# Reordered PE, ACT and DVE work in a hand-synchronised GNN stack: start-up transposes, edge passes, first attention head, row layers and final layer

A Trainium2 kernel in raw Bass, reviewed for correctness before it was run.

## The reference

~~~python
import numpy as np
import jax
import jax.numpy as jnp
def _softmax(x, axis=-1):
    return jax.nn.softmax(x, axis=axis)
def _gelu(x):
    return jax.nn.gelu(x, approximate=True)
def _silu(x):
    return jax.nn.silu(x)
def _sigmoid(x):
    return jax.nn.sigmoid(x)
def _layernorm(x, axis=-1, eps=1e-05):
    m = jnp.mean(x, axis=axis, keepdims=True)
    v = jnp.var(x, axis=axis, keepdims=True)
    return (x - m) / jnp.sqrt(v + eps)
def _scatter_add(tgt, idx, src, axis=0):
    return tgt.at[idx].add(src)
def _segment_sum(src, seg, n):
    return jax.ops.segment_sum(src, seg, n)
kernel_name = 'mk_gnn_preln_d4_gnn_r8_b7fc9b'
def setup_inputs(seed: int=0):
    np.random.seed(seed)
    _w = jnp.asarray
    def _rec_inputs():
        import jax
        import jax.numpy as jnp
        _gk = jax.random.key(seed)
        x = -0.0005963 + 1.001 * jax.random.normal(jax.random.fold_in(_gk, 1), (384, 1024), jnp.float32)
        src = jax.random.randint(jax.random.fold_in(_gk, 2), (6144,), 0, 384, jnp.int32)
        dst = jnp.minimum((384 * jax.random.uniform(jax.random.fold_in(_gk, 3), (6144,)) ** 2.0).astype(jnp.int32), 3071)
        _o = jnp.argsort(dst, stable=True)
        src = src[_o]
        dst = dst[_o]
        edge_type_5 = jax.random.randint(jax.random.fold_in(_gk, 13), (6144,), 0, 5, jnp.int32)
        edge_weight = -0.000130211 + 0.031236 * jax.random.normal(jax.random.fold_in(_gk, 14), (6144,), jnp.float32)
        return (x, src, dst, edge_type_5, edge_weight)
    x, src, dst, edge_type_5, edge_weight = _rec_inputs()
    def _L0_gnn_setup():
        import jax, jax.numpy as jnp
        import numpy as np
        N = 384
        E = 12288
        IN_F = 1024
        OUT_F = 1024
        H = 16
        D = OUT_F // H
        NUM_ETYPES = 4
        def _build_mask(edge_index, edge_type, edge_type_weights, dtype):
            src, dst = (edge_index[0], edge_index[1])
            w = jax.nn.softplus(edge_type_weights)
            mask = jnp.full((N, N), -jnp.inf, dtype=dtype)
            mask = mask.at[src, dst].set(w[edge_type - 1])
            diag = jnp.diagonal(mask)
            idx = jnp.arange(N)
            mask = mask.at[idx, idx].set(jnp.where(jnp.isneginf(diag), w[3], diag))
            return mask
        key = jax.random.key(seed)
        ks = jax.random.split(key, 20)
        p = lambda k, shape: jax.random.normal(k, shape, dtype=jnp.float32) * 0.02
        return {'x': jax.random.normal(ks[0], (N, IN_F), dtype=jnp.float32), 'edge_index': jax.random.randint(ks[1], (2, E), 0, N), 'edge_type': jax.random.randint(ks[2], (E,), 1, NUM_ETYPES + 1), 'edge_type_weights': jnp.ones((NUM_ETYPES,), jnp.float32) + 0.1 * jax.random.normal(ks[3], (NUM_ETYPES,), dtype=jnp.float32), 'wq': p(ks[4], (OUT_F, IN_F)), 'bq': p(ks[5], (OUT_F,)), 'wk': p(ks[6], (OUT_F, IN_F)), 'bk': p(ks[7], (OUT_F,)), 'wv': p(ks[8], (OUT_F, IN_F)), 'bv': p(ks[9], (OUT_F,)), 'wiq': p(ks[10], (OUT_F, OUT_F)), 'biq': p(ks[11], (OUT_F,)), 'wik': p(ks[12], (OUT_F, OUT_F)), 'bik': p(ks[13], (OUT_F,)), 'wiv': p(ks[14], (OUT_F, OUT_F)), 'biv': p(ks[15], (OUT_F,)), 'wo': p(ks[16], (OUT_F, OUT_F)), 'bo': p(ks[17], (OUT_F,))}
    _L0_gnn_all = _L0_gnn_setup()
    _L0_gnn_in = {k: v for k, v in _L0_gnn_all.items() if k in ('edge_type_weights', 'wq', 'bq', 'wk', 'bk', 'wv', 'bv', 'wiq', 'biq', 'wik', 'bik', 'wiv', 'biv', 'wo', 'bo')}
    del _L0_gnn_all
    def _L1_gnn_setup():
        import jax, jax.numpy as jnp
        import numpy as np
        N_NODES = 2048
        HID_IN = 1024
        HID_MID = 1500
        N_EDGES = 16384
        def _gcn_conv(x, W, b, src, dst, inv_sqrt_deg, n_nodes):
            h = x @ W
            norm = inv_sqrt_deg[src] * inv_sqrt_deg[dst]
            msg = h[src] * norm[:, None]
            out = jax.ops.segment_sum(msg, dst, num_segments=n_nodes)
            return out + b
        key = jax.random.key(seed)
        k1, k2, k3, k4, k5, k6 = jax.random.split(key, 6)
        x = jax.random.normal(k1, (N_NODES, HID_IN), dtype=jnp.float32)
        edge_index = jax.random.randint(k2, (2, N_EDGES), 0, N_NODES, dtype=jnp.int64)
        W1 = jax.random.normal(k3, (HID_IN, HID_MID), dtype=jnp.float32) / np.sqrt(HID_IN)
        b1 = jnp.zeros((HID_MID,), dtype=jnp.float32)
        W2 = jax.random.normal(k4, (HID_MID, HID_IN), dtype=jnp.float32) / np.sqrt(HID_MID)
        b2 = jnp.zeros((HID_IN,), dtype=jnp.float32)
        return {'x': x, 'edge_index': edge_index, 'W1': W1, 'b1': b1, 'W2': W2, 'b2': b2}
    _L1_gnn_all = _L1_gnn_setup()
    _L1_gnn_in = {k: v for k, v in _L1_gnn_all.items() if k in ('W1', 'b1', 'W2', 'b2')}
    del _L1_gnn_all
    def _L2_gnn_setup():
        import jax, jax.numpy as jnp
        import numpy as np
        N_NODES = 3125
        N_EDGES = 50000
        D = 1024
        def _sage_layer(h, edge_src, edge_dst, deg_inv, W_self, W_neigh, b):
            msg = h[edge_src]
            agg = jax.ops.segment_sum(msg, edge_dst, num_segments=h.shape[0])
            mean = agg * deg_inv[:, None]
            return h @ W_self + mean @ W_neigh + b
        key = jax.random.key(seed)
        ks = jax.random.split(key, 8)
        s = 1.0 / np.sqrt(D)
        return {'x': jax.random.normal(ks[0], (N_NODES, D), dtype=jnp.float32), 'edge_src': jax.random.randint(ks[1], (N_EDGES,), 0, N_NODES, dtype=jnp.int32), 'edge_dst': jax.random.randint(ks[2], (N_EDGES,), 0, N_NODES, dtype=jnp.int32), 'W_self0': jax.random.normal(ks[3], (D, D), dtype=jnp.float32) * s, 'W_neigh0': jax.random.normal(ks[4], (D, D), dtype=jnp.float32) * s, 'b0': jnp.zeros((D,), dtype=jnp.float32), 'W_self1': jax.random.normal(ks[5], (D, D), dtype=jnp.float32) * s, 'W_neigh1': jax.random.normal(ks[6], (D, D), dtype=jnp.float32) * s, 'b1': jnp.zeros((D,), dtype=jnp.float32)}
    _L2_gnn_all = _L2_gnn_setup()
    _L2_gnn_in = {k: v for k, v in _L2_gnn_all.items() if k in ('W_self0', 'W_neigh0', 'b0', 'W_self1', 'W_neigh1', 'b1')}
    del _L2_gnn_all
    def _L3_gnn_setup():
        import jax, jax.numpy as jnp
        import numpy as np
        INDIM = 1024
        OUTDIM = 1024
        NNZ = 8192
        N = 6250
        key = jax.random.key(seed)
        k1, k2, k3, k4, k5 = jax.random.split(key, 5)
        x = jax.random.normal(k1, (N, INDIM), dtype=jnp.float32)
        stdv = np.sqrt(6.0 / (INDIM + OUTDIM))
        nnz_weight = jax.random.uniform(k2, (NNZ,), dtype=jnp.float32, minval=-stdv, maxval=stdv)
        bias = jax.random.normal(k3, (OUTDIM,), dtype=jnp.float32) * 0.02
        row = jax.random.randint(k4, (NNZ,), 0, OUTDIM, dtype=jnp.int64)
        col = jax.random.randint(k5, (NNZ,), 0, INDIM, dtype=jnp.int64)
        edge_index = jnp.stack([row, col])
        return {'x': x, 'nnz_weight': nnz_weight, 'bias': bias, 'edge_index': edge_index}
    _L3_gnn_all = _L3_gnn_setup()
    _L3_gnn_in = {k: v for k, v in _L3_gnn_all.items() if k in ('bias',)}
    del _L3_gnn_all
    return {'x': x, 'src': src, 'dst': dst, 'edge_type_5': edge_type_5, 'edge_weight': edge_weight, 'L0_gnn_edge_type_weights': _L0_gnn_in['edge_type_weights'], 'L0_gnn_wq': _L0_gnn_in['wq'], 'L0_gnn_bq': _L0_gnn_in['bq'], 'L0_gnn_wk': _L0_gnn_in['wk'], 'L0_gnn_bk': _L0_gnn_in['bk'], 'L0_gnn_wv': _L0_gnn_in['wv'], 'L0_gnn_bv': _L0_gnn_in['bv'], 'L0_gnn_wiq': _L0_gnn_in['wiq'], 'L0_gnn_biq': _L0_gnn_in['biq'], 'L0_gnn_wik': _L0_gnn_in['wik'], 'L0_gnn_bik': _L0_gnn_in['bik'], 'L0_gnn_wiv': _L0_gnn_in['wiv'], 'L0_gnn_biv': _L0_gnn_in['biv'], 'L0_gnn_wo': _L0_gnn_in['wo'], 'L0_gnn_bo': _L0_gnn_in['bo'], 'L1_gnn_W1': _L1_gnn_in['W1'], 'L1_gnn_b1': _L1_gnn_in['b1'], 'L1_gnn_W2': _L1_gnn_in['W2'], 'L1_gnn_b2': _L1_gnn_in['b2'], 'L2_gnn_W_self0': _L2_gnn_in['W_self0'], 'L2_gnn_W_neigh0': _L2_gnn_in['W_neigh0'], 'L2_gnn_b0': _L2_gnn_in['b0'], 'L2_gnn_W_self1': _L2_gnn_in['W_self1'], 'L2_gnn_W_neigh1': _L2_gnn_in['W_neigh1'], 'L2_gnn_b1': _L2_gnn_in['b1'], 'L3_gnn_bias': _L3_gnn_in['bias']}
def reference(x, src, dst, edge_type_5, edge_weight, L0_gnn_edge_type_weights, L0_gnn_wq, L0_gnn_bq, L0_gnn_wk, L0_gnn_bk, L0_gnn_wv, L0_gnn_bv, L0_gnn_wiq, L0_gnn_biq, L0_gnn_wik, L0_gnn_bik, L0_gnn_wiv, L0_gnn_biv, L0_gnn_wo, L0_gnn_bo, L1_gnn_W1, L1_gnn_b1, L1_gnn_W2, L1_gnn_b2, L2_gnn_W_self0, L2_gnn_W_neigh0, L2_gnn_b0, L2_gnn_W_self1, L2_gnn_W_neigh1, L2_gnn_b1, L3_gnn_bias):
    import jax
    import jax.numpy as jnp
    def _L0_gnn_ref(x, edge_index, edge_type, edge_type_weights, wq, bq, wk, bk, wv, bv, wiq, biq, wik, bik, wiv, biv, wo, bo):
        import jax, jax.numpy as jnp
        import numpy as np
        N = 384
        E = 12288
        IN_F = 1024
        OUT_F = 1024
        H = 16
        D = OUT_F // H
        NUM_ETYPES = 4
        def _build_mask(edge_index, edge_type, edge_type_weights, dtype):
            src, dst = (edge_index[0], edge_index[1])
            w = jax.nn.softplus(edge_type_weights)
            mask = jnp.full((N, N), -jnp.inf, dtype=dtype)
            mask = mask.at[src, dst].set(w[edge_type - 1])
            diag = jnp.diagonal(mask)
            idx = jnp.arange(N)
            mask = mask.at[idx, idx].set(jnp.where(jnp.isneginf(diag), w[3], diag))
            return mask
        q = x @ wq.T + bq
        k = x @ wk.T + bk
        v = x @ wv.T + bv
        q2 = (q @ wiq.T + biq).reshape(N, H, D).transpose(1, 0, 2)
        k2 = (k @ wik.T + bik).reshape(N, H, D).transpose(1, 0, 2)
        v2 = (v @ wiv.T + biv).reshape(N, H, D).transpose(1, 0, 2)
        mask = _build_mask(edge_index, edge_type, edge_type_weights, x.dtype)
        scale = 1.0 / np.sqrt(D).astype(np.float32)
        scores = jnp.einsum('hnd,hmd->hnm', q2, k2) * scale + mask[None]
        attn = jax.nn.softmax(scores, axis=-1)
        out = jnp.einsum('hnm,hmd->hnd', attn, v2)
        out = out.transpose(1, 0, 2).reshape(N, OUT_F)
        return out @ wo.T + bo
    def _L1_gnn_ref(x, edge_index, W1, b1, W2, b2):
        import jax, jax.numpy as jnp
        import numpy as np
        N_NODES = 2048
        HID_IN = 1024
        HID_MID = 1500
        N_EDGES = 16384
        def _gcn_conv(x, W, b, src, dst, inv_sqrt_deg, n_nodes):
            h = x @ W
            norm = inv_sqrt_deg[src] * inv_sqrt_deg[dst]
            msg = h[src] * norm[:, None]
            out = jax.ops.segment_sum(msg, dst, num_segments=n_nodes)
            return out + b
        n = x.shape[0]
        loops = jnp.arange(n, dtype=edge_index.dtype)
        src = jnp.concatenate([edge_index[0], loops])
        dst = jnp.concatenate([edge_index[1], loops])
        deg = jax.ops.segment_sum(jnp.ones_like(dst, dtype=x.dtype), dst, num_segments=n)
        inv_sqrt_deg = jnp.where(deg > 0, jax.lax.rsqrt(jnp.maximum(deg, 1.0)), 0.0)
        h = _gcn_conv(x, W1, b1, src, dst, inv_sqrt_deg, n)
        h = jax.nn.relu(h)
        out = _gcn_conv(h, W2, b2, src, dst, inv_sqrt_deg, n)
        return out
    def _L2_gnn_ref(x, edge_src, edge_dst, W_self0, W_neigh0, b0, W_self1, W_neigh1, b1):
        import jax, jax.numpy as jnp
        import numpy as np
        N_NODES = 3125
        N_EDGES = 50000
        D = 1024
        def _sage_layer(h, edge_src, edge_dst, deg_inv, W_self, W_neigh, b):
            msg = h[edge_src]
            agg = jax.ops.segment_sum(msg, edge_dst, num_segments=h.shape[0])
            mean = agg * deg_inv[:, None]
            return h @ W_self + mean @ W_neigh + b
        N = x.shape[0]
        deg = jax.ops.segment_sum(jnp.ones_like(edge_dst, dtype=x.dtype), edge_dst, num_segments=N)
        deg_inv = 1.0 / jnp.maximum(deg, 1.0)
        h = jax.nn.relu(_sage_layer(x, edge_src, edge_dst, deg_inv, W_self0, W_neigh0, b0))
        out = _sage_layer(h, edge_src, edge_dst, deg_inv, W_self1, W_neigh1, b1)
        return out
    def _L3_gnn_ref(x, nnz_weight, bias, edge_index):
        import jax, jax.numpy as jnp
        import numpy as np
        INDIM = 1024
        OUTDIM = 1024
        NNZ = 8192
        N = 6250
        row, col = (edge_index[0], edge_index[1])
        W = jnp.zeros((OUTDIM, INDIM), dtype=nnz_weight.dtype).at[row, col].add(nnz_weight)
        return x @ W.T + bias
    edge_index = jnp.stack([src, dst])
    h = jnp.maximum(_layernorm(x, axis=-1), 0.0)
    x = x + _L0_gnn_ref(h, edge_index, edge_type_5, L0_gnn_edge_type_weights, L0_gnn_wq, L0_gnn_bq, L0_gnn_wk, L0_gnn_bk, L0_gnn_wv, L0_gnn_bv, L0_gnn_wiq, L0_gnn_biq, L0_gnn_wik, L0_gnn_bik, L0_gnn_wiv, L0_gnn_biv, L0_gnn_wo, L0_gnn_bo)
    h = jnp.maximum(_layernorm(x, axis=-1), 0.0)
    x = x + _L1_gnn_ref(h, edge_index, L1_gnn_W1, L1_gnn_b1, L1_gnn_W2, L1_gnn_b2)
    h = jnp.maximum(_layernorm(x, axis=-1), 0.0)
    x = x + _L2_gnn_ref(h, src, dst, L2_gnn_W_self0, L2_gnn_W_neigh0, L2_gnn_b0, L2_gnn_W_self1, L2_gnn_W_neigh1, L2_gnn_b1)
    h = jnp.maximum(_layernorm(x, axis=-1), 0.0)
    x = x + _L3_gnn_ref(h, edge_weight, L3_gnn_bias, edge_index)
    return x
_drawn_inputs = setup_inputs
def setup_inputs(seed=0):
    import zlib
    import numpy as np
    out = dict(_drawn_inputs(seed))
    spreads = {'L1_gnn_b1': (0.0, 0.1),
     'L1_gnn_b2': (0.0, 0.1),
     'L2_gnn_b0': (0.0, 0.1),
     'L2_gnn_b1': (0.0, 0.1)}
    factors = {'L0_gnn_edge_type_weights': 64.0,
     'L0_gnn_wq': 8.0,
     'L0_gnn_bq': 8.0,
     'L0_gnn_wk': 8.0,
     'L0_gnn_bk': 64.0,
     'L0_gnn_bv': 7.538,
     'L0_gnn_wiq': 8.0,
     'L0_gnn_biq': 42.075,
     'L0_gnn_wik': 8.0,
     'L0_gnn_bik': 64.0,
     'L0_gnn_biv': 4.761,
     'L0_gnn_bo': 2.953,
     'L3_gnn_bias': 3.803}
    for name, (base, spread) in spreads.items():
        noise = np.random.default_rng([zlib.crc32(name.encode()), seed]).standard_normal(out[name].shape)
        drawn = base * np.exp(spread * noise) if base else spread * noise
        out[name] = jnp.asarray(drawn.astype(out[name].dtype))
    for name, factor in factors.items():
        out[name] = (out[name] * factor).astype(out[name].dtype)
    return out
~~~

## The kernel before

This version passed the check below.

Parts that the change does not touch are left out, as marked.

~~~python
from contextlib import ExitStack
import concourse.bass as bass
from concourse import mybir
ALU = mybir.AluOpType
ACT = mybir.ActivationFunctionType
F32 = mybir.dt.float32
F32R = mybir.dt.float32r
I32 = mybir.dt.int32
BF16 = mybir.dt.bfloat16
F16 = mybir.dt.float16
P = 128
BANK = 512
EPS = 1e-5
FAR = -3.0e37
ROUND = 12582912.0
ETYPES = 4
GROUP_BITS = 5
LOWEST = 6
def gnn_stack(nc, x, src, dst, etype, eweight, etw, wq, bq, wk, bk, wv, bv, wiq, biq, wik, bik, wiv, biv,
              wo, bo, w1, b1, w2, b2, wself0, wneigh0, sb0, wself1, wneigh1, sb1, b3, out):
    N, F = x.shape
    NT, KT = N // P, F // P
    E = src.shape[0]
    G = E // P
    MID = w1.shape[1]
    MT = -(-MID // P)
    LASTM = MID - (MT - 1) * P
    H = 16
    D = F // H
    SCALE = float(D) ** -0.5
    HALF = F // BANK
    SLOTS = 4
    AHEAD = 3
    assert G * GROUP_BITS + LOWEST < 254 and E % P == 0 and N == NT * P and D == 64 and KT == 8
    with ExitStack() as ctx:
        def sb(name, shape, dt=F32):
            return ctx.enter_context(nc.sbuf_tensor(name, shape, dt))
        def sem(name):
            return ctx.enter_context(nc.semaphore(name))
# ... lines 40 to 62 left out
        ROWS = dict(q=0, iq=8, k=16, ik=24, v=32, iv=40, mid=48, s0=48 + MT)
        NB = ROWS["s0"] + KT
# ... lines 65 to 83 left out
        ps = ctx.enter_context(nc.psum_tensor("ps", [P, 8, BANK], F32))
# ... lines 85 to 98 left out
        FILL_TILES = [[b[:, j * N:(j + 1) * N] for b in bufs for j in range(n)] + [spare[:, 0:N], spare[:, N:2 * N]]
# ... lines 100 to 125 left out
        LAYER_IN = [a_t, b_t, a_t, b_t, a_t, b_t, q2]
        LAYER_OUT = [b_t, q2, b_t, k2, b_t]
        BIAS_COL = [ROWS[r] for r in ("q", "iq", "k", "ik", "v")]
        CONSTS = 10
        PARTS = [(t, slice(c, c + BANK)) for c in range(0, F, BANK) for t in range(NT)]
        PAIR = 2 * P
        PAIRS = KT // 2
        TURN_BANKS = ((6, 7, 5), (5, 3, 7))
        NORM_ACT = (2, 1, 2, NT)
        FILL = 6
        G2 = G - 2 * FILL
        assert G % SLOTS == 0 and G2 % SLOTS == 0
        GU = BANK // P
        U_DUPS = G // GU
        BITS, COUNTS, WEIGHTS = (6, 7, 0), (1, 2, 3), (4, 5, 6)
        assert U_DUPS * GU == G and U_DUPS + 2 <= 2 * KT
        TURNED = [wq, wiq, wk, wik, wv, wiv, wo]
# ... lines 143 to 147 left out
        U_END = U_S1 + KT
# ... lines 149 to 236 left out
        def _(sp_):
# ... lines 238 to 246 left out
            for name, v in (("q", bq), ("iq", biq), ("k", bk), ("ik", bik), ("v", bv), ("iv", biv), ("s0", sb0)):
                eng.dma_start(bias_rows[ROWS[name]:ROWS[name] + KT, :], v.rearrange("(k p) -> k p", p=P)).then_inc(bias_in, 16)
            full = (MT - 1) * P
            eng.dma_start(bias_rows[ROWS["mid"]:ROWS["mid"] + MT - 1, :],
                          b1[0:full].rearrange("(k p) -> k p", p=P)).then_inc(bias_in, 16)
            r = ROWS["mid"] + MT - 1
            eng.dma_start(bias_rows[r:r + 1, 0:LASTM], b1[full:MID].rearrange("(a n) -> a n", a=1)).then_inc(bias_in, 16)
            for s in range(2, SLOTS):
                eng.dma_start(raw[:, s, :], TURNED[0][s * P:(s + 1) * P, :]).then_inc(landed[s], 16)
# ... lines 256 to 309 left out
        def _(eng):
            eng.memset(bias_rows[:, :], 0.0).then_inc(consts, 1)
            eng.iota(iota_i[:, 0:P], pattern=[[1, P]], base=0, channel_multiplier=-1).then_inc(consts, 1)
            eng.wait_ge(consts, 2)
            eng.tensor_scalar(ident[:, :], iota_i[:, 0:P], 0.0, None, ALU.is_equal).then_inc(consts, 1)
            eng.tensor_scalar(later[:, :], iota_i[:, 0:P], 0.0, None, ALU.is_gt).then_inc(consts, 1)
            eng.tensor_scalar(part[:, :], iota_i[:, 0:1], -1.0, 1.0, ALU.mult, ALU.mult).then_inc(consts, 1)
# ... lines 317 to 379 left out
            for t in range(NT):
                d = adj[:, t, t * P:(t + 1) * P]
                eng.tensor_tensor(d, as32(d), ident[:, :], ALU.add).then_inc(adj_ready, 1)
            eng.wait_ge(pv_up, H)
            fill_rows(0)
            add_row(1)
            eng.wait_ge(w_used, U_W2)
            fill_rows(1)
            eng.wait_ge(h_up, HALF * NT)
            for t in range(NT):
                d = adj[:, t, t * P:(t + 1) * P]
                eng.tensor_tensor(d, as32(d), ident[:, :], ALU.subtract).then_inc(adj_ready, 1)
            add_row(2)
            eng.wait_ge(brow_in, 16 * 4)
# ... lines 394 to 398 left out
        def _(eng):
            def hi_of_unit(u, s, slot_free=True):
                if isinstance(u, int) and u >= U_W1:
                    if slot_free:
                        eng.wait_ge(w_used, u - 3)
                    eng.wait_ge(landed[s], 16 * (u // SLOTS + 1))
                    d, r = unit_part(u, ring_hi), unit_part(u, raw)
                    eng.activation(d, r, ACT.Copy).then_inc(w_hi, 1)
                else:
                    eng.wait_ge(turned_up, u + 1)
                    tp = 2 * (s % 2)
# ... lines 410 to 436 left out
            hi_of_unit(1, 1)
            eng.wait_ge(turned_small, 1)
            eng.activation(bias[:, :], ps[:, 7, 0:NB], ACT.Copy).then_inc(small_read, 1)
            eng.wait_ge(turned_small, 2)
            eng.activation(idx[:, :, :], ps[:, 6, 0:5 * G].rearrange("p (a g) -> p a g", a=5), ACT.Copy)\
               .then_inc(small_read, 1)
# ... lines 443 to 448 left out
            def edges_out():
# ... lines 450 to 452 left out
                with eng.Fori(1, G2 // SLOTS) as i:
                    for s in range(SLOTS):
                        eng.wait_ge(hot_ready, i * SLOTS + (G + s + 1))
                        eng.wait_ge(hot_used, i * SLOTS + (G + s - 3))
                        weigh(i * SLOTS + s, s)
                eng.wait_ge(hot_used, G + G2)
                eng.activation(wedge[:, 1, :], ps[:, WEIGHTS[1], 0:N], ACT.Copy).then_inc(wedge_ready, 1)
            def isd_roots():
# ... lines 461 to 474 left out
            def v_out_hi(i, t):
                if t < NT - 1:
                    eng.wait_ge(v_up, i * (NT - 1) + t + 1)
                else:
                    eng.wait_ge(w_used, 5 * KT + 2 * i + 2)
                eng.activation(v_n[0][:, t, i * PAIR:(i + 1) * PAIR], pair_out(i, t), ACT.Copy).then_inc(v_hi, 1)
            def exps(h):
                for t in range(NT):
                    eng.wait_ge(nmx_ready, h + 1)
                    eng.activation(prob(h, t), prob(h, t), ACT.Exp, bias=stat(nmx, h, t),
                                   accum_out=stat(rs, h, t)).then_inc(exp_done, 1)
            def probs_hi(h, par):
                for j in range(NT):
                    eng.wait_ge(pt_up, h * NT + j + 1)
                    eng.activation(b_t[0][:, par * NT + j, :], ps[:, 3 + j, 0:N], ACT.Copy).then_inc(pt_hi, 1)
            def heads_hi(h, pair, par):
                r = slice(D * par, D * par + D)
                eng.wait_ge(pv_up, h + 1)
                b = ROWS["iv"] + pair
                eng.activation(q2[0][r, bass.ds(pair, 1), :], ps[r, 6 + par:7 + par, 0:N],
                               ACT.Identity, bias=bias[r, b:b + 1]).then_inc(o_hi, 1)
            for L in range(len(TURNED)):
                if L == 6:
                    probs_hi(0, 0)
                    for h in range(H):
                        if h:
                            heads_hi(h - 1, (h - 1) // 2, (h - 1) % 2)
                        if h + 1 < H:
                            probs_hi(h + 1, (h + 1) % 2)
                        if h + AHEAD < H:
                            exps(h + AHEAD)
                    heads_hi(H - 1, (H - 1) // 2, (H - 1) % 2)
                if L == 2:
                    edges_out()
                    softplus_steps()
                if L == 4:
                    isd_roots()
                if L < 5:
                    with eng.Fori(0, KT // SLOTS) as i:
                        for s in range(SLOTS):
                            hi_of_unit(i * SLOTS + (L * KT + s + 2), (s + 2) % SLOTS)
                            turned_out(L, i * SLOTS + (L * KT + s), i * SLOTS + s, s)
                else:
                    for i in range(PAIRS):
                        for j in range(2):
                            hi_of_unit(L * KT + 2 * i + 2 + j, (2 * i + 2 + j) % SLOTS)
                        if L == 5:
                            for t in range(NT):
                                v_out_hi(i, t)
                                if i == PAIRS - 1:
                                    exps(t)
            def relu_tile(n, o, u, dst, rows=P):
                eng.wait_ge(w_used, u + 1)
                if n >= SLOTS:
                    eng.wait_ge(m_lo, n - SLOTS + 1)
                b = ROWS["mid"] + o if n < MT else ROWS["s0"] + o
                t = tmp_t[0:rows, n % SLOTS, :]
                eng.activation(t, ps[0:rows, 4 + n % 2, 0:N], ACT.Relu, bias=bias[0:rows, b:b + 1]).then_inc(m_r, 1)
                eng.wait_ge(m_r, n + 1)
                eng.activation(dst[0][0:rows, o, :], t, ACT.Copy).then_inc(m_hi, 1)
            def aggregated_hi(n, dst):
                for k in range(KT):
                    eng.wait_ge(g_m, n + k + 1)
                    eng.activation(dst[0][:, k, :], tmp_t[:, k, :], ACT.Copy).then_inc(g_hi, 1)
            norms(1)
            norms_hi(1, b_n)
            aggregated_hi(0, a_t)
            for o in range(MT):
                relu_tile(o, o, U_W1 + o, m_t, P if o < MT - 1 else LASTM)
                hi_of_unit(U_W1 + o + 2, (o + 2) % SLOTS)
            for k in range(MT):
                hi_of_unit(U_W2 + k + 2, (k + 2) % SLOTS)
            def rows_hi(n, u_last, dst, scaled):
                for half in range(HALF):
                    for t in range(NT):
                        if half * NT + t < HALF * NT - 1:
                            eng.wait_ge(z_up, n + half * NT + t + 1)
                        else:
                            eng.wait_ge(w_used, u_last + 1)
                        d = dst[0][:, t, half * BANK:(half + 1) * BANK]
                        q = ps[:, 2 * t + half, :]
                        scale = col_isd[:, t:t + 1] if scaled else 1.0
                        eng.activation(d, q, ACT.Copy, scale=scale).then_inc(z_hi, 1)
            rows_hi(0, U_S0 - 1, b_n, True)
# ... lines 559 to 562 left out
            for o in range(KT):
                hi_of_unit(U_S0 + 2 * o + 2, (2 * o + 2) % SLOTS)
                relu_tile(MT + o, o, U_S0 + 2 * o + 1, k2)
                hi_of_unit(U_S0 + 2 * o + 3, (2 * o + 3) % SLOTS)
            eng.wait_ge(wedge_added, 2 * NT)
            for k in range(NT):
                eng.activation(b_t[0][:, k, :], wedge[:, k, :], ACT.Copy).then_inc(wedge_hi, 1)
            for k in range(KT):
                hi_of_unit(U_N1 + k + 2, (k + 2) % SLOTS)
            rows_hi(HALF * NT - 1, U_S1 - 1, c_n, False)
            for k in range(KT - 2):
# ... lines 574 to 584 left out
        def _(eng):
# ... lines 586 to 590 left out
            def lo_of_unit(u, s):
                eng.wait_ge(w_hi, u + 1)
                if isinstance(u, int) and u >= U_W1:
                    d, r, h = (unit_part(u, b) for b in (ring_lo, raw, ring_hi))
                    eng.tensor_tensor(d, r, as32(h), ALU.subtract).then_inc(w_lo, 1)
                else:
                    tp = 2 * (s % 2)
                    eng.tensor_tensor(ring_lo[:, s, :], ps[:, tp:tp + 2, :].rearrange("p b c -> p (b c)"),
# ... lines 599 to 622 left out
            def turn_lo(n, tiles, dst):
                banks = TURN_BANKS[n // KT]
                for k in range(tiles):
                    eng.wait_ge(t_hi, n + k + 1)
                    eng.scalar_tensor_tensor(dst[1][:, k, :], ps[:, banks[k % 3], 0:N], 0.0, as32(dst[0][:, k, :]),
                                             ALU.max, ALU.subtract).then_inc(t_lo, 1)
            for t in range(NT):
                eng.wait_ge(x_in[t], 16)
# ... lines 631 to 644 left out
            def find_dups(u):
                for g in range(GU * u, GU * (u + 1)):
                    if g:
                        eng.wait_ge(keys_read, g)
                    else:
                        eng.wait_ge(small_read, 2)
                        eng.wait_ge(consts, CONSTS)
# ... lines 652 to 667 left out
                link(eng.tensor_copy(wt_hi[:, :], idx[:, 3, :]))
                link(eng.tensor_tensor(wt_lo[:, :], idx[:, 3, :], as32(wt_hi[:, :]), ALU.subtract))
            def hot_rows1(g, s):
                g1 = bass.ds(g, 1)
                eng.tensor_scalar(hot[:, s, 0, :], iota_h[:, :], idx[:, 0, g1], None, ALU.is_equal)
                eng.tensor_scalar(hot[:, s, 1, :], iota_h[:, :], idx[:, 1, g1], pow2_i[:, g1].bitcast(F32),
                                  ALU.is_equal, ALU.mult)
                eng.tensor_scalar(hot[:, s, 2, :], iota_h[:, :], idx[:, 1, g1], None,
                                  ALU.is_equal).then_inc(hot_ready, 1)
            def hot_rows2(g, s):
                g1 = bass.ds(g, 1)
                eng.tensor_scalar(hot_dst[:, s, :], iota[:, :], idx[:, 1, g1], None, ALU.is_equal)
                if s == SLOTS - 1:
                    eng.tensor_scalar(hot_wl[:, s, :], iota[:, :], idx[:, 0, g1], wt_lo[:, g1], ALU.is_equal, ALU.mult)
                eng.tensor_scalar(hot[:, s, 2, :], iota_h[:, :], idx[:, 0, g1], None,
                                  ALU.is_equal).then_inc(hot_ready, 1)
            def edges_out():
                with eng.Fori(1, G // SLOTS) as i:
                    for s in range(SLOTS):
                        eng.wait_ge(hot_used, i * SLOTS + (s - 3))
                        hot_rows1(i * SLOTS + s, s)
                for s in range(SLOTS):
                    eng.wait_ge(hot_used, G + s - 3)
                    hot_rows2(s, s)
                eng.wait_ge(xb_ready, NT)
                for t in range(NT):
                    eng.tensor_scalar(mask_i[:, t, :], ps[:, BITS[t], 0:N].bitcast(I32), 23, None,
                                      ALU.logical_shift_right).then_inc(bits_read, 1)
                for t in range(NT):
                    eng.tensor_copy(adj[:, t, :], ps[:, COUNTS[t], 0:N]).then_inc(adj_raw, 1)
                with eng.Fori(1, G2 // SLOTS) as i:
                    for s in range(SLOTS):
                        eng.wait_ge(hot_used, i * SLOTS + (G + s - 3))
                        eng.wait_ge(weighed, i * SLOTS + (s - 3))
                        hot_rows2(i * SLOTS + s, s)
                eng.wait_ge(hot_used, G + G2)
                for t in (0, 2):
                    eng.tensor_copy(wedge[:, t, :], ps[:, WEIGHTS[t], 0:N]).then_inc(wedge_ready, 1)
            def degrees():
                eng.wait_ge(deg_up, 1)
                dcol = ps[:, 7, N:N + 2 * NT].rearrange("p (t a) -> p t a", a=2)[:, :, 0]
                drow = ps[:, 7, 0:N]
                link(eng.tensor_scalar(row_isd[:, :], drow, 1.0, None, ALU.add))
                link(eng.tensor_scalar(col_isd[:, 0:NT], dcol, 1.0, None, ALU.add))
                eng.reciprocal(row_isd[:, :], row_isd[:, :])
                eng.reciprocal(col_isd[:, 0:NT], col_isd[:, 0:NT]).then_inc(isd_sq, 1)
                link(eng.tensor_scalar(row_inv[:, :], drow, 1.0, None, ALU.max))
                link(eng.tensor_scalar(col_inv[:, 0:NT], dcol, 1.0, None, ALU.max))
# ... lines 716 to 745 left out
            for L in range(len(TURNED)):
# ... lines 747 to 763 left out
                if L < 2:
                    for o in range(KT):
# ... lines 766 to 768 left out
                        if u < U_DUPS:
                            find_dups(u)
                        elif u == U_DUPS:
                            powers()
                        elif u == U_DUPS + 1:
                            for s in range(SLOTS):
                                hot_rows1(s, s)
                elif L < 5:
                    with eng.Fori(0, KT // SLOTS) as i:
                        for s in range(SLOTS):
                            lo_of_unit(i * SLOTS + (L * KT + s + 2), (s + 2) % SLOTS)
                            turned_out(L, i * SLOTS + (L * KT + s), i * SLOTS + s, s)
                else:
                    for i in range(PAIRS):
                        for j in range(2):
# ... lines 784 to 834 left out
            add_wedge(0)
            for o in range(MT):
                relu_lo(o, o, m_t, P if o < MT - 1 else LASTM)
                lo_of_unit(U_W1 + o + 2, (o + 2) % SLOTS)
            for k in range(MT):
                lo_of_unit(U_W2 + k + 2, (k + 2) % SLOTS)
            def rows_lo(n, dst, scaled):
                for half in range(HALF):
                    for t in range(NT):
# ... lines 844 to 847 left out
                        if scaled:
                            last = eng.scalar_tensor_tensor(lo, q, col_isd[:, t:t + 1], as32(hi), ALU.mult,
                                                            ALU.subtract)
                        else:
                            last = eng.tensor_tensor(lo, q, as32(hi), ALU.subtract)
                        last.then_inc(z_lo, 1)
# ... lines 854 to 876 left out
            for o in range(KT):
                lo_of_unit(U_S0 + 2 * o + 2, (2 * o + 2) % SLOTS)
                relu_lo(MT + o, o, k2)
                lo_of_unit(U_S0 + 2 * o + 3, (2 * o + 3) % SLOTS)
            eng.wait_ge(wedge_hi, NT)
# ... lines 882 to 884 left out
            for k in range(KT):
                lo_of_unit(U_N1 + k + 2, (k + 2) % SLOTS)
            rows_lo(HALF * NT, c_n, False)
            for k in range(KT - 2):
                lo_of_unit(U_S1 + k + 2, (k + 2) % SLOTS)
            eng.wait_ge(xb_ready, 3 * NT)
            for half in range(HALF):
                for t in range(NT):
                    if half * NT + t < HALF * NT - 1:
                        eng.wait_ge(s_up, half * NT + t + 1)
                    else:
                        eng.wait_ge(w_used, U_END)
                    xs = x_sb[:, t, half * BANK:(half + 1) * BANK]
                    eng.tensor_tensor(xs, ps[:, 2 * t + half, :], xs, ALU.add).then_inc(s_added, 1)
            eng.wait_ge(s_added, HALF * NT)
            def last_lo(t):
                eng.wait_ge(t_hi, 2 * KT + t + 1)
                cols = slice(t * P, (t + 1) * P)
                eng.scalar_tensor_tensor(a_t[1][:, 0:NT, cols], last_turn(t), 0.0, as32(a_t[0][:, 0:NT, cols]),
                                         ALU.max, ALU.subtract).then_inc(t_lo, 1)
            def last_add(t):
                eng.wait_ge(xb_ready, 3 * NT + 2 * t + 1)
                eng.wait_ge(f_up, t + 1)
                eng.tensor_tensor(x_sb[:, t, 0:N], ps[:, t, 0:N], x_sb[:, t, 0:N], ALU.add).then_inc(x4_ready, 1)
            for t in range(NT):
                for half in range(HALF):
                    b = t * HALF + half
                    add_aggregated(b, HALF * NT, half, t, col_inv, x3_ready)
                    if half == 0 and t:
                        coefs(3, t - 1)
                variance(t, NT * (2 * HALF + PAIRS) + b + 1)
                if t:
                    last_lo(t - 1)
            coefs(3, NT - 1)
            last_lo(NT - 1)
            for t in range(NT):
                last_add(t)
        @block.tensor
        def _(eng):
            def mm3(out_, l, r, first, last):
                eng.matmul(out_, l[0], r[0], start=first, stop=False)
                eng.matmul(out_, l[1], r[0], start=False, stop=False)
                return eng.matmul(out_, l[0], r[1], start=False, stop=last)
            def turn_unit(landed_value, s):
                eng.wait_ge(landed[s], landed_value)
                for k in range(KT):
                    tr = eng.transpose(ps[:, 2 * (s % 2) + k // 4, (k % 4) * P:(k % 4 + 1) * P],
                                       raw[:, s, k * P:(k + 1) * P], ident[:, :])
                tr.then_inc(turned_up, 1)
            eng.wait_ge(consts, 3)
            turn_unit(16, 0)
            turn_unit(16, 1)
            def turn(n, tiles, norm):
                banks = TURN_BANKS[n // KT]
                for k in range(tiles):
                    if k >= 3:
                        eng.wait_ge(t_lo, n + k - 2)
                    for t in range(NT):
                        if k == 0:
                            wait_normed(eng, norm, t)
                        tr = eng.transpose(ps[:, banks[k % 3], t * P:(t + 1) * P], tmp_n[:, t, k * P:(k + 1) * P],
                                           ident[:, :])
                    tr.then_inc(t_up, 1)
            turn(0, KT, 0)
            eng.wait_ge(bias_in, 16 * 9)
            eng.wait_ge(t_lo, KT)
            eng.transpose(ps[:, 7, 0:NB], bias_rows[:, :], ident[0:NB, 0:NB]).then_inc(turned_small, 1)
            def ids():
                eng.wait_ge(ids_flat, 1)
                for j in range(5):
                    tr = eng.transpose(ps[:, 6, j * G:(j + 1) * G], stage[:, j * P:(j + 1) * P], ident[0:G, 0:G])
                tr.then_inc(turned_small, 1)
                eng.wait_ge(small_read, 2)
            def keys(u):
                if u == 0:
                    ids()
                if u >= 2:
                    eng.wait_ge(keys_read, GU * (u - 1))
                for j in range(GU):
                    g = GU * u + j
                    tr = eng.transpose(ps[:, 6 + u % 2, j * P:(j + 1) * P],
                                       idx[:, 4, g:g + 1].to_broadcast([P, P]), ident[:, :])
                tr.then_inc(keys_up, 1)
            def edge_pass1(g, s, first, last):
                eng.wait_ge(hot_ready, g + 1)
                for m in range(NT):
                    l = hot[:, s, 0, m * P:(m + 1) * P]
                    eng.matmul(ps[:, BITS[m], 0:N], l, hot[:, s, 1, :], start=first, stop=last)
                    mm = eng.matmul(ps[:, COUNTS[m], 0:N], l, hot[:, s, 2, :], start=first, stop=last)
                mm.then_inc(hot_used, 1)
            def edge_pass2(g, s, first, last):
                eng.wait_ge(weighed, g - G + 1)
                for m in range(NT):
                    if first and m == 2:
                        eng.wait_ge(bits_read, 1)
                    l = hot_dst[:, s, m * P:(m + 1) * P]
                    eng.matmul(ps[:, WEIGHTS[m], 0:N], l, hot_wh[:, s, :], start=first, stop=False)
                    mm = eng.matmul(ps[:, WEIGHTS[m], 0:N], l, hot_wl[:, s, :], start=False, stop=last)
                mm.then_inc(hot_used, 1)
            def edges_in():
                eng.wait_ge(w_lo, 2 * KT + 2)
# ... lines 986 to 1007 left out
            def turned_unit(L, u, s, landed_value, bank_free=True, x_split=False):
# ... lines 1009 to 1013 left out
                if landed_value is not None:
                    turn_unit(landed_value, (s + 2) % SLOTS)
                for k in range(KT):
                    if k == KT - 1 and L in (1, 3, 5):
                        eng.wait_ge(acc_free, L * KT)
                    if x_split:
                        eng.wait_ge(t_lo, k + 1)
                    mm = mm3(ps[:, 4 + s % 2, 0:N], ring(s, k), [b[:, k, :] for b in LAYER_IN[L]], k == 0, k == KT - 1)
                mm.then_inc(w_used, 1)
            def scores(h):
                r = slice(D * (h % 2), D * (h % 2) + D)
                for t in range(NT):
                    if h >= 1:
                        eng.wait_ge(sc_read, (h - 1) * NT + t + 1)
                    mm3(ps[:, t, 0:N], [q[r, h // 2, t * P:(t + 1) * P] for q in q2], [k[r, h // 2, :] for k in k2],
                        True, True).then_inc(sc_up, 1)
            def turn_probs(h):
                for j in range(NT):
                    if h >= 1:
                        eng.wait_ge(pt_lo, (h - 1) * NT + j + 1)
                    for t in range(NT):
                        if j == 0:
                            eng.wait_ge(p_ready, h * NT + t + 1)
                        tr = eng.transpose(ps[:, 3 + j, t * P:(t + 1) * P], prob(h, t, slice(j * P, (j + 1) * P)),
                                           ident[:, :])
                    tr.then_inc(pt_up, 1)
            def attend(h, par):
# ... lines 1041 to 1047 left out
            def pair(L, i):
                u = L * KT + 2 * i
                eng.wait_ge(w_lo, u + 2)
                for v in (u + 2, u + 3):
                    if v < U_W1:
                        turn_unit(16 * (v // SLOTS + 1), v % SLOTS)
                if i == 0:
                    if L == 5:
# ... lines 1056 to 1059 left out
                for t in range(NT):
                    if i * NT + t >= 4:
                        eng.wait_ge(v_lo if L == 5 else x1_ready, i * NT + t - 3)
                    for k in range(KT):
                        mm = mm3(pair_out(i, t), [b[:, k, t * P:(t + 1) * P] for b in LAYER_IN[L]],
                                 [b[:, s:s + 2, k * P:(k + 1) * P] for b in (ring_hi, ring_lo)], k == 0, k == KT - 1)
                    if t < NT - 1:
                        mm.then_inc(v_up if L == 5 else y_up, 1)
                    else:
                        mm.then_inc(w_used, 2)
                    if L == 5 and i == PAIRS - 1:
                        if t == 0:
                            eng.wait_ge(w_lo, u + 4)
                        scores(t)
            for L in range(len(TURNED)):
                if L == 2:
                    edges_in()
                if L < 2:
                    for o in range(KT):
                        u = L * KT + o
                        turned_unit(L, u, u % SLOTS, 16 * ((u + 2) // SLOTS + 1), u >= 2, u == 0)
                        if u < U_DUPS:
                            keys(u)
                elif L < 5:
                    with eng.Fori(0, KT // SLOTS) as i:
                        for s in range(SLOTS):
                            v = L * KT + s + 2
                            turned_unit(L, i * SLOTS + (L * KT + s), s, i * 16 + 16 * (v // SLOTS + 1))
                else:
                    for i in range(PAIRS):
                        pair(L, i)
# ... lines 1091 to 1099 left out
            def aggregate(n, act, parts):
                for k in range(KT):
# ... lines 1102 to 1105 left out
                    for s in range(NT):
                        for j in range(2):
                            mm = eng.matmul(ps[:, 6 + k % 2, 0:N], act[j][:, s, k * P:(k + 1) * P], adj[:, s, :],
                                            start=s == 0 and j == 0, stop=s == NT - 1 and j == 1)
                    mm.then_inc(g_up, 1)
            def relu_unit(n, u, act, first, last, m=P, counts=None):
                s = u % SLOTS
                eng.wait_ge(w_lo, u + 1)
                if first and n >= 2:
                    eng.wait_ge(m_r, n - 1)
                for k in range(KT):
                    if counts is not None:
                        eng.wait_ge(counts[0], counts[1] + k + 1)
                    mm = mm3(ps[0:m, 4 + n % 2, 0:N], ring(s, k, m), [b[:, k, :] for b in act],
                             first and k == 0, last and k == KT - 1)
                mm.then_inc(w_used, 1)
            def rows_layer(act, u0, tiles, lastrows, ready, up, bank_free):
                for k in range(tiles):
                    u = u0 + k
                    r = P if k < tiles - 1 else lastrows
                    eng.wait_ge(w_lo, u + 1)
                    eng.wait_ge(m_lo, ready + k + 1)
                    for half in range(HALF):
                        for t in range(NT):
# ... lines 1130 to 1134 left out
                            if half * NT + t == HALF * NT - 1:
                                mm.then_inc(w_used, 1)
                            elif k == tiles - 1:
                                mm.then_inc(up, 1)
            def aggregate_rows(b, half, t, act, done):
                if b >= 2:
                    eng.wait_ge(done, b - 1)
                for s in range(NT):
                    for j in range(2):
                        mm = eng.matmul(ps[:, 6 + b % 2, :], adj[:, s, t * P:(t + 1) * P],
                                        act[j][:, s, half * BANK:(half + 1) * BANK],
                                        start=s == 0 and j == 0, stop=s == NT - 1 and j == 1)
                mm.then_inc(h_up, 1)
            def fill(chunk):
                for j in range(FILL):
                    eng.wait_ge(fill_ready, chunk * FILL + j + 1)
                    d, wh, wl = FILL_TILES[chunk][3 * j:3 * j + 3]
                    for m in range(NT):
                        eng.matmul(ps[:, m, 0:N], d[:, m * P:(m + 1) * P], wh, start=j == 0, stop=False)
                        mm = eng.matmul(ps[:, m, 0:N], d[:, m * P:(m + 1) * P], wl, start=False, stop=j == FILL - 1)
                mm.then_inc(fill_up, 1)
            fill(0)
            eng.wait_ge(adj_ready, NT)
            aggregate(0, b_n, 0)
            for o in range(MT):
                relu_unit(o, U_W1 + o, a_t, True, True, P if o < MT - 1 else LASTM,
                          (g_lo, 0) if o == 0 else None)
            eng.wait_ge(wedge_added, NT)
            rows_layer(m_t, U_W2, MT, LASTM, 0, z_up, lambda b: eng.wait_ge(m_r, MT) if b == 0 else None)
            for half in range(HALF):
                eng.wait_ge(z_lo, (half + 1) * NT)
                for t in range(NT):
                    aggregate_rows(half * NT + t, half, t, b_n, x2_ready)
            fill(1)
            turn(KT, KT, 2)
            relu_unit(MT, U_S0, a_t, True, False, P, (t_lo, KT))
            eng.wait_ge(adj_ready, 2 * NT)
            aggregate(KT, c_n, len(PARTS))
            for o in range(KT):
                if o:
                    relu_unit(MT + o, U_S0 + 2 * o, a_t, True, False)
                relu_unit(MT + o, U_S0 + 2 * o + 1, b_t, False, True, P, (g_lo, KT) if o == 0 else None)
            eng.wait_ge(wedge_added, 2 * NT)
            rows_layer(k2, U_N1, KT, P, MT, z_up, lambda b: eng.wait_ge(m_r, MT + KT) if b == 0 else None)
            rows_layer(k2, U_S1, KT, P, MT, s_up, lambda b: eng.wait_ge(z_lo, HALF * NT + b + 1))
            eng.wait_ge(z_lo, 2 * HALF * NT)
            for t in range(NT):
                for half in range(HALF):
                    aggregate_rows(t * HALF + half, half, t, c_n, x3_ready)
            eng.wait_ge(wedge_lo, NT)
            def turn_last(t):
                wait_normed(eng, 3, t)
                for k in range(NT):
                    tr = eng.transpose(ps[:, NT + t, k * P:(k + 1) * P], tmp_n[:, t, k * P:(k + 1) * P], ident[:, :])
                tr.then_inc(t_up, 1)
            turn_last(0)
            for t in range(NT):
                if t + 1 < NT:
                    turn_last(t + 1)
                eng.wait_ge(t_lo, 2 * KT + t + 1)
                for k in range(NT):
                    mm = mm3(ps[:, t, 0:N], [a[:, k, t * P:(t + 1) * P] for a in a_t], [b[:, k, :] for b in b_t],
                             k == 0, k == NT - 1)
                mm.then_inc(f_up, 1)
_INS = ['x', 'src', 'dst', 'edge_type_5', 'edge_weight', 'L0_gnn_edge_type_weights', 'L0_gnn_wq', 'L0_gnn_bq',
        'L0_gnn_wk', 'L0_gnn_bk', 'L0_gnn_wv', 'L0_gnn_bv', 'L0_gnn_wiq', 'L0_gnn_biq', 'L0_gnn_wik', 'L0_gnn_bik',
        'L0_gnn_wiv', 'L0_gnn_biv', 'L0_gnn_wo', 'L0_gnn_bo', 'L1_gnn_W1', 'L1_gnn_b1', 'L1_gnn_W2', 'L1_gnn_b2',
        'L2_gnn_W_self0', 'L2_gnn_W_neigh0', 'L2_gnn_b0', 'L2_gnn_W_self1', 'L2_gnn_W_neigh1', 'L2_gnn_b1',
        'L3_gnn_bias']
def kernel(**inputs):
    import numpy as _np
    import concourse.bacc as _bacc
    from concourse import mybir as _mybir
    from concourse.bass_utils import run_bass_kernel_spmd as _run
    nc = _bacc.Bacc("TRN2", target_bir_lowering=False, num_devices=1)
    arrays, args = {}, []
    for name in _INS:
        a = _np.ascontiguousarray(inputs[name])
        arrays[f"in_{name}_dram"] = a
        args.append(nc.dram_tensor(f"in_{name}_dram", a.shape, _mybir.dt.from_np(a.dtype), kind="ExternalInput").ap())
    shape = arrays["in_x_dram"].shape
    args.append(nc.dram_tensor("out_0_dram", shape, _mybir.dt.float32, kind="ExternalOutput").ap())
# ... lines 1217 to 1220 left out
~~~

## The change

The change shortens stalls between engines without altering any arithmetic. It lets PE turn the normalised x before the second weight unit, and merges the bias transpose with the index transposes. It starts pass 2 of the edge work earlier around the PSUM readout, evacuates head 0's probabilities before the third exponential, and delays a row layer's bank wait until the first bank that needs it. In the last layer it regroups the transposes and low-part splits so that DVE and PE wait less on each other.

~~~diff
--- before.py
+++ after.py
@@ -494,9 +494,8 @@
                 eng.activation(q2[0][r, bass.ds(pair, 1), :], ps[r, 6 + par:7 + par, 0:N],
                                ACT.Identity, bias=bias[r, b:b + 1]).then_inc(o_hi, 1)
             for L in range(len(TURNED)):
                 if L == 6:
-                    probs_hi(0, 0)
                     for h in range(H):
                         if h:
                             heads_hi(h - 1, (h - 1) // 2, (h - 1) % 2)
                         if h + 1 < H:
@@ -521,8 +520,10 @@
                         if L == 5:
                             for t in range(NT):
                                 v_out_hi(i, t)
                                 if i == PAIRS - 1:
+                                    if t == NT - 1:
+                                        probs_hi(0, 0)
                                     exps(t)
             def relu_tile(n, o, u, dst, rows=P):
                 eng.wait_ge(w_used, u + 1)
                 if n >= SLOTS:
@@ -685,13 +686,17 @@
                 with eng.Fori(1, G // SLOTS) as i:
                     for s in range(SLOTS):
                         eng.wait_ge(hot_used, i * SLOTS + (s - 3))
                         hot_rows1(i * SLOTS + s, s)
-                for s in range(SLOTS):
+                for s in range(SLOTS - 1):
                     eng.wait_ge(hot_used, G + s - 3)
                     hot_rows2(s, s)
                 eng.wait_ge(xb_ready, NT)
                 for t in range(NT):
+                    if t == 0:
+                        eng.wait_ge(hot_used, G)
+                    elif t == 1:
+                        hot_rows2(SLOTS - 1, SLOTS - 1)
                     eng.tensor_scalar(mask_i[:, t, :], ps[:, BITS[t], 0:N].bitcast(I32), 23, None,
                                       ALU.logical_shift_right).then_inc(bits_read, 1)
                 for t in range(NT):
                     eng.tensor_copy(adj[:, t, :], ps[:, COUNTS[t], 0:N]).then_inc(adj_raw, 1)
@@ -909,15 +914,16 @@
             for t in range(NT):
                 for half in range(HALF):
                     b = t * HALF + half
                     add_aggregated(b, HALF * NT, half, t, col_inv, x3_ready)
+                    if half == 0 and t == 2:
+                        last_lo(0)
                     if half == 0 and t:
                         coefs(3, t - 1)
                 variance(t, NT * (2 * HALF + PAIRS) + b + 1)
-                if t:
-                    last_lo(t - 1)
             coefs(3, NT - 1)
-            last_lo(NT - 1)
+            last_lo(1)
+            last_lo(2)
             for t in range(NT):
                 last_add(t)
         @block.tensor
         def _(eng):
@@ -932,9 +938,8 @@
                                        raw[:, s, k * P:(k + 1) * P], ident[:, :])
                 tr.then_inc(turned_up, 1)
             eng.wait_ge(consts, 3)
             turn_unit(16, 0)
-            turn_unit(16, 1)
             def turn(n, tiles, norm):
                 banks = TURN_BANKS[n // KT]
                 for k in range(tiles):
                     if k >= 3:
@@ -945,20 +950,20 @@
                         tr = eng.transpose(ps[:, banks[k % 3], t * P:(t + 1) * P], tmp_n[:, t, k * P:(k + 1) * P],
                                            ident[:, :])
                     tr.then_inc(t_up, 1)
             turn(0, KT, 0)
-            eng.wait_ge(bias_in, 16 * 9)
-            eng.wait_ge(t_lo, KT)
-            eng.transpose(ps[:, 7, 0:NB], bias_rows[:, :], ident[0:NB, 0:NB]).then_inc(turned_small, 1)
-            def ids():
+            turn_unit(16, 1)
+            def small():
+                eng.wait_ge(bias_in, 16 * 9)
+                eng.transpose(ps[:, 7, 0:NB], bias_rows[:, :], ident[0:NB, 0:NB]).then_inc(turned_small, 1)
                 eng.wait_ge(ids_flat, 1)
                 for j in range(5):
                     tr = eng.transpose(ps[:, 6, j * G:(j + 1) * G], stage[:, j * P:(j + 1) * P], ident[0:G, 0:G])
                 tr.then_inc(turned_small, 1)
                 eng.wait_ge(small_read, 2)
             def keys(u):
                 if u == 0:
-                    ids()
+                    small()
                 if u >= 2:
                     eng.wait_ge(keys_read, GU * (u - 1))
                 for j in range(GU):
                     g = GU * u + j
@@ -1159,9 +1164,9 @@
             for o in range(MT):
                 relu_unit(o, U_W1 + o, a_t, True, True, P if o < MT - 1 else LASTM,
                           (g_lo, 0) if o == 0 else None)
             eng.wait_ge(wedge_added, NT)
-            rows_layer(m_t, U_W2, MT, LASTM, 0, z_up, lambda b: eng.wait_ge(m_r, MT) if b == 0 else None)
+            rows_layer(m_t, U_W2, MT, LASTM, 0, z_up, lambda b: eng.wait_ge(m_r, MT) if b == 2 else None)
             for half in range(HALF):
                 eng.wait_ge(z_lo, (half + 1) * NT)
                 for t in range(NT):
                     aggregate_rows(half * NT + t, half, t, b_n, x2_ready)
@@ -1174,9 +1179,9 @@
                 if o:
                     relu_unit(MT + o, U_S0 + 2 * o, a_t, True, False)
                 relu_unit(MT + o, U_S0 + 2 * o + 1, b_t, False, True, P, (g_lo, KT) if o == 0 else None)
             eng.wait_ge(wedge_added, 2 * NT)
-            rows_layer(k2, U_N1, KT, P, MT, z_up, lambda b: eng.wait_ge(m_r, MT + KT) if b == 0 else None)
+            rows_layer(k2, U_N1, KT, P, MT, z_up, lambda b: eng.wait_ge(m_r, MT + KT) if b == 2 else None)
             rows_layer(k2, U_S1, KT, P, MT, s_up, lambda b: eng.wait_ge(z_lo, HALF * NT + b + 1))
             eng.wait_ge(z_lo, 2 * HALF * NT)
             for t in range(NT):
                 for half in range(HALF):
@@ -1188,10 +1193,11 @@
                     tr = eng.transpose(ps[:, NT + t, k * P:(k + 1) * P], tmp_n[:, t, k * P:(k + 1) * P], ident[:, :])
                 tr.then_inc(t_up, 1)
             turn_last(0)
             for t in range(NT):
-                if t + 1 < NT:
-                    turn_last(t + 1)
+                if t == 1:
+                    turn_last(1)
+                    turn_last(2)
                 eng.wait_ge(t_lo, 2 * KT + t + 1)
                 for k in range(NT):
                     mm = mm3(ps[:, t, 0:N], [a[:, k, t * P:(t + 1) * P] for a in a_t], [b[:, k, :] for b in b_t],
                              k == 0, k == NT - 1)
~~~

## The check

The check is the build for the chip, then a run in the instruction-level simulator with its race detector on. The run must end, and the outputs must be finite and agree with the reference within bounds. The ways it can end:

A. it passes
B. a data race: two accesses to the same memory (SBUF, PSUM or DRAM) that nothing orders, a PSUM bank conflict among them
C. a semaphore race: a wait that different increments can meet, or an increment or clear that is not ordered with a wait and can change what the wait sees
D. deadlock or hang: instructions wait on each other for ever, whether the build finds the cycle, the simulator stops, or the run times out
E. NaN or inf turns up in an output or on the way
F. wrong values: finite, but they differ from the reference by more than the check allows
G. a read of memory that was never written or still holds another tile's data, or an access out of bounds
H. the build refuses the kernel: no space, an operand or instruction that the hardware rules do not allow, or a check of the builder such as low-precision accumulation
I. the chip stops the program with an error

## The review, before the run

**Start-up (PE).**
- `turn_unit(16, 1)` now follows `turn(0, KT, 0)`. It writes banks 2 and 3, while the turn uses 6, 7 and 5.
- ACT runs `hi_of_unit(1, 1)` directly before `wait_ge(turned_small, 1)`. The old PE incremented that only after `t_lo >= KT`, so ACT's half of the turn must already precede `hi_of_unit(1, 1)`. No cycle arises.
- The bias transpose into bank 7 lost its `wait_ge(t_lo, KT)`. `small()` runs from `keys(0)`, after `turned_unit(0, 0, ...)` with `x_split` true. That call waits `t_lo >= k + 1` up to k = 7, so `t_lo >= 8` still holds before banks 7 and 6 are overwritten.
- `keys(1)` reuses bank 7 only after `small_read >= 2`. ACT already needed `turned_small >= 2` before going on, so it gains no new dependency.

**Edge passes (DVE).**
- Slot 3 was last read by group G-1, so it needs `hot_used >= G`. That wait moved to t == 0, ahead of both the bank 6 read and `hot_rows2(3, 3)`.
- Slots 0 to 2 keep G-3, G-2 and G-1. `hot_ready` still rises in order to G+4.
- PE's first pass-2 group needs `weighed >= 1` and, for bank 6, `bits_read >= 1`. Neither needs slot 3.
- `hot_rows2(3, 3)` now sits behind `xb_ready >= NT`. Before, `xb_ready` already had to arrive while PE was held at `bits_read`. A cycle would need its producer to wait for slot 3, which is implausible, but that code is not shown.

**Head 0 (ACT).**
- `probs_hi(0, 0)` now precedes `exps(2)`. The steady loop already issues `probs_hi(h + 1)` before `exps(h + 3)`, and this is the same pattern at h = -1.
- It needs `pt_up`, hence `p_ready` for head 0, which needs only `exps(0)`.
- It writes `b_t[0][:, 0:3]`, an operand of layer 5. `pt_up` comes from PE transposes after the last layer-5 matmul in PE order, so this write after read is ordered.
- A deadlock would need hidden DVE code to wait for head 2's exponential before normalising head 0.

**Row layers (PE).**
- The order is half outer, t inner, and the bank is `2*t + half`: 0, 2, 4, 1, 3, 5. `rows_hi` reads in that order, and the S1 lambda fits b = half*NT + t.
- Relu tiles occupy banks 4 and 5, first touched at b = 2. Waiting for `m_r` there is enough; bank 5 comes at b = 5.
- Banks 0 and 2 last held the fill sums and are protected by `wedge_added`. Bank 3's second turn is covered by `t_lo` up to 2*KT.
- The Trainium skill's PSUM page forbids two engines in one bank and quadrant at once; different banks are safe.

**Final layer.** This deserves the least trust, because three engines must agree.
- Old DVE put `last_lo(0)` before `coefs(3, 1)` and `last_lo(1)` before `coefs(3, 2)`. ACT must therefore already issue hi(0) before norm(1) and hi(1) before norm(2).
- New DVE: add 4, lo 0, coefs 1, add 5, variance 2, coefs 2, lo 1, lo 2.
- New PE: turn 0, mm 0, turn 1, turn 2, mm 1, mm 2.
- Add 4 needs aggregate 4, which PE issues before `turn_last(0)`; aggregate 5 needs only adds 0 to 3. lo 0 needs turn 0 and hi 0, and releases mm 0.
- Turn 1 follows coefs 1 and allows hi 1. Turn 2 needs coefs 2, which DVE now issues before lo 1. Everything drains.
- Turns use banks 3, 4 and 5; products use 0, 1 and 2. Their earlier `s_up` readers precede the coefficients in DVE order. Column slices of `a_t` are disjoint per t.

**Counts and numerics.** `t_up`, `t_hi`, `t_lo`, `f_up`, `turned_up` and `turned_small` keep their totals, order and single producing engine. No operand, shape, dtype or accumulation flag changes, and no new unwritten read appears.

Chances: A 86, B 4, C 1, D 6, E 0.5, F 1, G 0.5, H 0.5, I 0.5.

Forecast: A

## The result

The version passed the check.

## Which parts matter

Each of these was run through the same check:

- the change without its part at lines 1178 to 1193 (from `rows_layer(k2, U_N1, KT, P, MT, z_up, lambda b: eng.wait_ge(m_r, MT + `) of the kernel before: passed the check

## Why

The version passed, and each moved step still has an ordering wait in front of it. For several places part of the proof rests on lines left out, read through the fact that the old version also passed.

**Start-up.** The bias transpose writes bank 7, which `turn(0, KT, 0)` used for tiles 1, 4 and 7.
- The explicit `eng.wait_ge(t_lo, KT)` is gone. However, `small()` runs from `keys(0)`, after the first `turned_unit` call, whose `if x_split:` wait reaches `t_lo >= 8` at k = 7.
- Calling `small()` before that unit would have left PE with only `t_lo >= 5`, from the turn's own wait at k = 7. Tile 7 in bank 7 could then be overwritten before it was read.
- Moving `turn_unit(16, 1)` behind the turn needs ACT and DVE to handle at least the first five turned tiles before unit 1. The old version would have deadlocked otherwise, as the hindsight works out.

**Edge passes.** `hot_used` rises once per group.
- After the shortened loop DVE has seen only G-1.
- `eng.wait_ge(hot_used, G)` at t == 0 covers the reads of the `BITS` and `COUNTS` banks, bank 6 first, and the rewrite of slot 3 by `hot_rows2(SLOTS - 1, SLOTS - 1)`.
- Without that line DVE could read bank 6, and later rewrite slot 3, while group G-1 was still in flight.
- PE's `eng.wait_ge(bits_read, 1)` is met by the t == 0 read alone, so slot 3 may come after it.

**Head 0.** `probs_hi(0, 0)` before `exps(2)` is the steady loop's order, `probs_hi(h + 1, ...)` before `exps(h + AHEAD)`, taken one step back. Its writes into `b_t[0]` come after `v_out_hi(PAIRS - 1, NT - 1)` in ACT order, whose wait for `w_used >= 5 * KT + 8` is met by the last layer-5 product. The wait on `pt_up` alone does not show this in the printed code: PE issues `scores(0)` before the last pair's products for row tiles 1 and 2, and the call of `turn_probs(0)` is left out.

**Row layers.** `rows_hi` reads bank `2 * t + half` with half outermost, so the banks come as 0, 2, 4, 1, 3, 5.
- The relu tiles use banks 4 and 5.
- MT is 12. At tile 11 PE has waited for `m_r >= 10`, so tile 10 in bank 4 is not yet known to be read.
- A wait at b == 2 stands before the first relu bank is written. Bank 4 is covered a second time there: `eng.wait_ge(w_lo, u + 1)` at u = U_W2 needs DVE's split of that unit, which waits for ACT's copy of it, and ACT issues that copy after relu tile 10 and its wait for `m_r >= 11`. Tile 11 in bank 5, first rewritten at b == 5, has no such second cover among the printed waits.
- Banks 0 and 2 held the fill sums, and the `wedge_added` wait still stands in front of them.

**Final layer.** In DVE order the new code is add 4, lo 0, coefs 1, add 5, variance 2, coefs 2, lo 1, lo 2. In PE order it is turn 0, product 0, turn 1, turn 2, product 1, product 2.
- lo 0 needs only turn 0 and its high half, and it releases product 0.
- Turn 1 needs coefs 1, and turn 2 needs coefs 2. Both stand in DVE's queue before lo 1.
- Had `last_lo(1)` stood before `coefs(3, 1)`, DVE would have waited for turn 1's high half. PE's turn 1 would have waited for the normalisation that needs coefs 1, queued behind that wait.

**The run with a part left out.** It restored two things: the wait at b == 0 in the `U_N1` row layer, and PE's old order, with `turn_last(t + 1)` before products 0 and 1. It passed too. The new DVE order therefore works with either PE order, and neither part is needed for the pass.

**Not settled.** No run isolates the start-up, edge, head 0 or `U_W2` parts, and the slips named here were not run. The body of `rows_layer` where the banks are chosen, ACT's last steps and DVE's softmax are left out. No timing is shown, so whether the change is faster is open.

## On a chip

The pass shows the orderings in the simulator and says nothing of speed or behaviour on silicon. The Trainium skill's PSUM page states that a bank collision on the chip gives wrong data, sometimes without the error being raised near the edge of the overlap. The moved waits in front of banks 4, 5, 6 and 7 would therefore still need a comparison of outputs on hardware; no chip run is shown.

## The review in hindsight

The forecast was right. What decided it was finding, for each wait removed or moved, the one that still stands: `t_lo >= 8` through `x_split`, `hot_used >= G` at t == 0, and `m_r` at the first relu bank. The final layer was then traced with DVE's and PE's queues written out and ACT's order inferred from the old version. Calling that layer the least trusted place was sound; the run with the old PE order restored also passed.

One real gap lies in the start-up part. "No cycle arises" was concluded from ACT alone. DVE's split of unit 1 waits on `w_hi`, so if DVE had issued it before `turn_lo`, moving `turn_unit(16, 1)` behind the turn would have hung.

The printed code closes this. ACT's high half of unit 1 comes after its high halves of the turned tiles, as the review showed. In the old PE order, turned tile 3 already waited for `t_lo >= 1`. With unit 1's split first on DVE, the old version would have deadlocked, yet it passed.

The claim that `p_ready` for head 0 "needs only `exps(0)`" leans on DVE lines left out. The review half admits this in its next remark about hidden DVE code. Its statement that `pt_up` comes after the last layer-5 matmul likewise leans on the left-out call of `turn_probs(0)`; the printed `w_used` wait in `v_out_hi` is what settles that ordering.

## What to carry to other kernels

When an explicit wait is deleted, look for a later wait on the same semaphore that already stands between the old place and the new one, and check that its count reaches the last tile using that bank. When a bank wait is delayed inside a loop, list the banks in loop order and stop at the first one another engine may still be reading. When work is regrouped across engines, write the queues side by side and check every engine that takes part. A passing earlier version can show which order an engine must already have, because another order would have hung it.
